# A change to a kernel

A Trainium2 kernel in raw Bass. Each change is traced through the code before it is run; then its result is given, and at the end why.

## The inputs

From the reference program:

~~~python
kernel_name = 'mk_xattn_ffn_d2_seqx_r4_2d2a1c'
~~~

The reference program's inputs, by name, type and shape:

~~~text
x: float32 [8, 256, 256]
ctx_1024: float32 [8, 256, 256]
L0_xattn_igate_w: float32 [8, 768]
L0_xattn_igate_b: float32 [8]
L0_xattn_fgate_w: float32 [8, 768]
L0_xattn_fgate_b: float32 [8]
L0_xattn_norm_w: float32 [256]
L0_ffn_Wg: float32 [256, 32]
L0_ffn_W1: float32 [32, 256, 128]
L0_ffn_W2: float32 [32, 128, 256]
L0_ffn_W3: float32 [32, 256, 128]
L0_ffn_Ws1: float32 [256, 256]
L0_ffn_Ws2: float32 [256, 256]
L0_ffn_Ws3: float32 [256, 256]
L1_xattn_pe: float32 [512, 64]
L1_xattn_W_in: float32 [256, 256]
L1_xattn_b_in: float32 [256]
L1_xattn_g_ln: float32 [256]
L1_xattn_beta_ln: float32 [256]
L1_xattn_Wp1: float32 [64, 320]
L1_xattn_bp1: float32 [320]
L1_xattn_Wp2: float32 [320, 256]
L1_xattn_bp2: float32 [256]
L1_xattn_a: float32 [1]
L1_xattn_g1: float32 [256]
L1_xattn_be1: float32 [256]
L1_xattn_W1a: float32 [256, 512]
L1_xattn_b1a: float32 [512]
L1_xattn_W1b: float32 [512, 256]
L1_xattn_b1b: float32 [256]
L1_xattn_g2: float32 [256]
L1_xattn_be2: float32 [256]
L1_xattn_W2a: float32 [256, 512]
L1_xattn_b2a: float32 [512]
L1_xattn_W2b: float32 [512, 256]
L1_xattn_b2b: float32 [256]
L1_ffn_w_router: float32 [256, 8]
L1_ffn_w_gating: float32 [256, 8]
L1_ffn_w_gate: float32 [8, 256, 1024]
L1_ffn_w_up: float32 [8, 256, 1024]
L1_ffn_w_down: float32 [8, 1024, 256]
~~~

## The kernel

This version passes the check below. Parts that the changes do not touch are left out, as marked.

~~~python
import concourse.bass as bass
from concourse import mybir
from contextlib import ExitStack
F32 = mybir.dt.float32
F32R = mybir.dt.float32r
BF16 = mybir.dt.bfloat16
U32 = mybir.dt.uint32
I32 = mybir.dt.int32
ALU = mybir.AluOpType
ACT = mybir.ActivationFunctionType
AXX = mybir.AxisListType.X
P = 128
B, SEQ, D = 8, 256, 256
NT = B * SEQ // P
# ... lines 15 to 19 left out
BLK = 512
UW = 3 * BLK
EPS = 1e-5
ARENA = 212800 // 64 * 64
U_FA, U_FB, U_L1 = 1, 3, 5
N_L1 = 32
TILES = B * SEQ * TOPK // P + E0
PAIRS = TILES // 2
EW = 3 * D
RING = 6
SLOT = (3, 4, 5, 0, 1, 2)
FAR = float(1 << 20)
U8 = 8
PLAIN = 32
M_FA = 4
# ... lines 35 to 41 stand in the diff
        base = (nc.sbuf_base + 63) // 64 * 64
        ctx.enter_context(nc.sbuf_tensor("arena", [P, ARENA], mybir.dt.uint8))
        top = [base]
        start, end = {}, {}
        def at(name, shape, dt=F32, off=None):
            n = 2 if dt == BF16 else 4
            for s in shape[1:]:
                n *= s
            n = (n + 63) // 64 * 64
            if off is None:
                off = top[0]
                top[0] += n
            start[name], end[name] = off, off + n
            return nc.alloc_sbuf_tensor_at(name, shape, dt, offset=off)
        x = at("x", [P, NT, D])
        dcw = at("dcw", [P, NT, D])
        ya = at("ya", [P, NT, D])
        xn = at("xn", [P, NT, D])
        xTH = at("xTH", [P, 2, NT * P], F32R)
        xTL = at("xTL", [P, 2, NT * P], F32R)
        wS = at("wS", [P, 2, UW])
        wH = at("wH", [P, 2, UW], F32R)
        wL = at("wL", [P, 2, UW], F32R)
        sg = at("sg", [P, 2, 512])
        hF = at("hF", [P, 2, 512])
        hH = at("hH", [P, 2, 512], F32R)
        hL = at("hL", [P, 2, 512], F32R)
        tF = at("tF", [P, 2, 512])
        ident = at("ident", [P, P])
        bcv = at("bcv", [P, 7, D])
        cols = at("cols", [P, 19])
        sc0 = at("sc0", [P, NT, E0])
        sc1 = at("sc1", [P, NT, E0])
        sc2 = at("sc2", [P, NT, E0])
# ... lines 76 to 79 left out
        mv = at("mv", [P, NT, 2])
# ... lines 81 to 95 left out
        wk = at("wk", [P, NT, TOPK])
        idS = at("idS", [P, NT, TOPK], U32)
        idG = at("idG", [P, NT, TOPK], U32)
# ... lines 99 to 102 left out
        tri = at("tri", [P, 2, P], BF16)
# ... lines 104 to 124 left out
        eS = at("eS", [P, 3, EW])
# ... lines 126 to 144 left out
        hC = at("hC", [P, B, 512], F32, start["xn"])
        xnA = at("xnA", [P, 4, D], F32, start["xn"])
        xnB = at("xnB", [P, 4, D], F32, end["xnA"])
        xnL = at("xnL", [P, 4, D], F32, end["xnB"])
        rawA = at("rawA", [P, 2, 2, BLK], F32, start["xTL"])
        fH = at("fH", [P, 2, 2, BLK], F32R, start["eS"])
        fL0 = at("fL0", [P, 2, BLK], F32R, end["xnL"])
        fL1 = at("fL1", [P, 2, BLK], F32R, start["sg"])
        bT = at("bT", [P, 2, D], F32R, start["bcv"])
# ... lines 154 to 168 stand in the diff
        xl = at("xl", [P, 4, 2, D], F32, start["ya"])
        yo = at("yo", [P, 4, 2, D], F32, end["xl"])
        rhH = at("rhH", [P, 2, 2, P], F32R, start["sg"])
        rhL = at("rhL", [P, 2, 2, P], F32R, end["rhH"])
        rs_ = at("rs_", [P, 2, 2, P], F32, start["hF"])
        rh = at("rh", [P, 2, 2, P], F32, end["rs_"])
        cmpt = at("cmpt", [1, TILES, E0], F32, start["dcw"])
        upf = at("upf", [1, PAIRS + 4], F32, end["cmpt"])
        downf = at("downf", [1, PAIRS + 4], F32, end["upf"])
        downw = at("downw", [1, PAIRS + 4], I32, end["downf"])
        lgT = at("lgT", [E0, NT * P], F32, start["vext"])
        yg = at("yg", [P, 4, TOPK, D], F32, start["vext"])
        assert end["yg"] <= end["vext"]
        zn = at("zn", [P, B, 2, D], F32, start["ya"])
# ... lines 183 to 205 left out
        ps = ctx.enter_context(nc.psum_tensor("ps", [P, 8, 512], F32))
        def sem(name):
            return ctx.enter_context(nc.semaphore(name))
# ... lines 209 to 212 left out
        first_loaded = sem("first_loaded")
        inverse_loaded = sem("inverse_loaded")
        filter_moved = sem("filter_moved")
        stage_loaded = [sem("stage0_loaded"), sem("stage1_loaded")]
# ... lines 217 to 267 left out
        xT_copied = sem("xT_copied")
        xT_high = sem("xT_high")
        xT_low = sem("xT_low")
# ... lines 271 to 274 left out
        shifted_done = sem("shifted_done")
        exp_done = sem("exp_done")
        chosen_done = sem("chosen_done")
# ... lines 278 to 287 stand in the diff
        counts_read = sem("counts_read")
        slots_done = sem("slots_done")
        table_done = sem("table_done")
# ... lines 291 to 303 left out
        tM_done = sem("tM_done")
        tHT_done = sem("tHT_done")
        tH_high = sem("tH_high")
# ... lines 307 to 313 stand in the diff
        up_done = sem("up_done")
        silu_done = sem("silu_done")
        mul_done = sem("mul_done")
# ... lines 317 to 320 left out
        evac_done = sem("evac_done")
        block = ctx.enter_context(nc.Block())
        def wait(eng, s, value):
            if not (isinstance(value, int) and value <= 0):
                eng.wait_ge(s, value)
# ... lines 326 to 328 left out
            elif value > 0:
                eng.wait_ge(shared_low, value)
        def pairs_done(k):
# ... lines 332 to 337 stand in the diff
        @block.sync
        def _(sp):
            xv = dram["x"].rearrange("b (h p) d -> p (b h) d", p=P)
            cv = dram["ctx"].rearrange("b (h p) d -> p (b h) d", p=P)
            sp.dma_start(ident[:, :], dram["ident"]).then_inc(const_loaded, 16)
            sp.dma_start(x[:, :, :], xv).then_inc(x_loaded, 16)
            sp.dma_start(cx[:, :, :], cv).then_inc(ctx_loaded, 16)
            for t, n in ((gwt, "gw"), (gbias, "gbias"), (maskT, "maskT"), (bcv, "bcv"), (cols, "cols"), (iot, "iot"), (tilen, "tilen"),
                         (tri, "tri"), (wg0, "wg0"), (wg1, "wg1"), (alog, "alog"), (nl, "nl")):
                sp.dma_start(t[tuple(slice(None) for _ in t.shape)], dram[n]).then_inc(const_loaded, 16)
            def load(u, slot, src, plain=False):
                wait(sp, w_low, u - 1)
                sp.dma_start(blocks(wS, slot, plain), src.rearrange("p (a c) -> p a c", c=BLK)).then_inc(stage_loaded[slot], 16)
            sp.wait_ge(zero_done, 1)
            zv = xs_d.rearrange("(a p c) d -> a p (c d)", p=P, c=UW // D)
            for a in range(TILES * D // UW):
                sp.dma_start(zv[a], qM[:, 6:12, :].rearrange("p i c -> p (i c)")).then_inc(zeros_stored, 16)
            sp.wait_ge(gates_done, 1)
            sp.wait_ge(vext_done, 1)
            for t, n in ((FZ, "fz"), (FW, "fw"), (Win, "win"), (peT, "pet"), (Wp1, "wp1"), (Wp2, "wp2")):
                sp.dma_start(t[tuple(slice(None) for _ in t.shape)], dram[n]).then_inc(conv_loaded, 16)
            sp.wait_ge(pv_done, B * NH)
            sp.dma_start(GI[:, :, :], dram["gi"]).then_inc(inverse_loaded, 16)
            sp.wait_ge(zlin_done, B)
            sp.dma_start(sS[:, :], dram["w0"][0]).then_inc(stage_loaded[0], 16)
            sp.wait_ge(zeros_stored, 16 * (TILES * D // UW))
            sp.wait_ge(filter_moved, 1)
            sp.wait_ge(up_done, 8)
            for i in range(2):
                sp.dma_start(rawA[:, i, :, :], dram["wab"][i].rearrange("p (a c) -> p a c", c=BLK)).then_inc(first_loaded, 16)
            for e in range(E0):
                wait(sp, ew_ready, e - 2)
                sp.dma_start(eS[:, e % 3, :], dram["wr"][e]).then_inc(estage_loaded[e % 3], 16)
            sp.wait_ge(tile_done, TILES + 1)
            for i in range(2):
                sp.dma_start(blocks(wS, 1 - i, True), dram["wab"][2 + i].rearrange("p (a c) -> p a c", c=BLK)).then_inc(stage_loaded[1 - i], 16)
            with sp.Fori(0, N_L1 // 2) as it:
                load(it * 2 + U_L1, 1, dram["w1"][bass.ds(it * 2, 1)].rearrange("a p c -> (a p) c"))
                load(it * 2 + U_L1 + 1, 0, dram["w1"][bass.ds(it * 2 + 1, 1)].rearrange("a p c -> (a p) c"))
            ov = out_d.rearrange("b (h p) d -> p (b h) d", p=P)
            for g in range(4):
                sp.wait_ge(evac_done, 4 * (M_L1 + 4 * N_L1) - 16 + 4 * (g + 1))
                sp.dma_start(ov[:, 4 * g:4 * g + 4, :], x[:, 4 * g:4 * g + 4, :]).then_inc(out_stored, 16)
            sp.wait_ge(out_stored, 64)
        @block.vector
        def _(dve):
            steps = [0]
            def link(ins):
                steps[0] += 1
                ins.then_inc(dve_step, 1)
                dve.wait_ge(dve_step, steps[0])
            lns = [0]
            def layernorm(src, dst, counted=False, between=None):
# ... lines 391 to 397 left out
                dve.tensor_scalar(ve[:, :], mv[:, :, 1], EPS, None, ALU.add).then_inc(var_done, 1)
# ... lines 399 to 412 left out
            def statistics(src, g):
                for n in range(4 * g, 4 * g + 4):
                    last = dve.bn_stats(st[:, n, :], src[:, n, :])
                link(last)
# ... lines 417 to 540 left out
            def evacuate(m, n, g, pair, dst, scale):
                dve.wait_ge(down_done, n + 1)
                wait(dve, evac_done, m * 4)
                for t in range(4):
                    tile = 4 * g + t
                    acc = ps[:, 4 + 2 * pair + t // 2, (t % 2) * 256:(t % 2) * 256 + 256]
# ... lines 547 to 678 left out
            def hidden_low(q, b):
                dve.wait_ge(tH_high, q + 1)
                wait(dve, tile_done, pairs_done(q - 1))
                dve.tensor_tensor(rhL[:, b, :, :], ps[:, 4 + b, 0:D].rearrange("p (t c) -> p t c", t=2), f32(rhH[:, b, :, :]),
                                  ALU.subtract).then_inc(tH_low, 1)
# ... lines 684 to 707 left out
            body(PAIRS // 4 - 1, last=True)
            tile_out(PAIRS - 1, 1, 3, (PAIRS // 4 - 1) * 16)
# ... lines 710 to 756 stand in the diff
                dve.wait_ge(silu_done, n + 1)
# ... lines 758 to 827 stand in the diff
            smb = sm[:, :, :].unsqueeze(3).to_broadcast([P, NT, 2, E1])
            dve.wait_ge(logits_done, 2)
            link(dve.tensor_reduce(sm[:, :, :], l1, AXX, ALU.max))
            link(dve.tensor_tensor(s1, l1, smb, ALU.subtract))
# ... lines 832 to 834 left out
            link(dve.reciprocal(sm[:, :, :], sm[:, :, :]))
# ... lines 836 to 839 left out
            link(dve.reciprocal(sm2[:, :], sm2[:, :]))
# ... lines 841 to 844 left out
            def expert_step(it, local):
                n, b = it * 16 + (8 * U_L1 + local), local % 2
                wait_low(dve, n - 1)
                dve.wait_ge(silu_done, n + 1)
                dve.tensor_tensor(hF[:, b, :], sg[:, b, :], ps[:, 2 + b, :], ALU.mult).then_inc(mul_done, 1)
                dve.wait_ge(mul_done, n + 1 - PLAIN)
                wait(dve, down_done, n - 1)
                dve.tensor_copy(hH[:, b, :], hF[:, b, :]).then_inc(h_high, 1)
            def expert_low(it, local):
                n, b = it * 16 + (8 * U_L1 + local), local % 2
                dve.wait_ge(h_high, n + 1 - PLAIN)
                dve.tensor_tensor(hL[:, b, :], hF[:, b, :], f32(hH[:, b, :]), ALU.subtract).then_inc(h_low, 1)
            def mixed(it, pair, half):
# ... lines 858 to 860 left out
                for t in (2 * half, 2 * half + 1):
                    tile = pair % 4 * 4 + t
                    acc = ps[:, 4 + 2 * (pair % 2) + t // 2, (t % 2) * D:(t % 2) * D + D]
# ... lines 864 to 879 left out
        def _(act):
# ... lines 881 to 942 left out
            def transposed(r, gain=None, offset=None, groups=range(4)):
                for j in range(2 * groups[0], 2 * groups[-1] + 2):
# ... lines 945 to 950 left out
                    else:
                        last = act.activation(tF[:, c, :], ps[:, j % 4, :], ACT.Identity,
                                              scale=cols[:, gain + c:gain + c + 1], bias=cols[:, offset + c:offset + c + 1])
# ... lines 954 to 958 left out
            def split_high(u, slot, loaded, plain=False):
                act.wait_ge(stage_loaded[slot], loaded)
                wait(act, down_done, (u - 1) * 8)
                act.activation(blocks(wH, slot, plain), blocks(wS, slot, plain), ACT.Copy).then_inc(w_high, 1)
# ... lines 963 to 1015 left out
            def hidden_high(q, b):
                act.wait_ge(tHT_done, q + 1)
                wait(act, tile_done, pairs_done(q - 1))
                act.activation(rhH[:, b, :, :], ps[:, 4 + b, 0:D].rearrange("p (t c) -> p t c", t=2), ACT.Copy).then_inc(tH_high, 1)
            act.wait_ge(scattered, 64 * 16)
            act.wait_ge(evac_done, 4 * M_FA)
# ... lines 1022 to 1042 left out
                body(it)
            body(PAIRS // 4 - 1, last=True)
            store_pair(PAIRS - 2, 2)
# ... lines 1046 to 1123 stand in the diff
            act.wait_ge(shifted_done, 2)
            s1 = sc0[:, :, 0:16]
            act.activation(s1, s1, ACT.Exp).then_inc(exp_done, 1)
            def experts(it, last):
                for local in range(16):
                    silu(it * 16 + (8 * U_L1 + local), local % 2, PLAIN)
                    if local == 2:
                        split_high(it * 2 + (U_L1 + 1), 0, it * 16 + 16 * (U_L1 // 2 + 1))
                    if local == 10 and not last:
                        split_high(it * 2 + (U_L1 + 2), 1, it * 16 + 16 * (U_L1 // 2 + 1))
# ... lines 1134 to 1137 left out
        def _(pool):
            steps = [0]
            def link(ins):
                steps[0] += 1
                ins.then_inc(pool_step, 1)
                pool.wait_ge(pool_step, steps[0])
# ... lines 1144 to 1192 left out
            def split_low(u, slot, plain=False):
                pool.wait_ge(w_high, u + 1)
                pool.tensor_tensor(blocks(wL, slot, plain), blocks(wS, slot, plain), f32(blocks(wH, slot, plain)),
                                   ALU.subtract).then_inc(w_low, 1)
            def low(n, b):
                pool.wait_ge(h_high, n + 1)
                pool.tensor_tensor(hL[:, b, :], hF[:, b, :], f32(hH[:, b, :]), ALU.subtract).then_inc(h_low, 1)
            def split_expert(e):
                high, low_ = eHL[:, SLOT[e % RING], 0, :], eHL[:, SLOT[e % RING], 1, :]
                if e >= RING:
                    pool.wait_ge(tile_done, pool.value_load(ptab[0:1, e - RING:e - RING + 1], min_val=1, max_val=TILES + 1))
                pool.wait_ge(estage_loaded[e % 3], e // 3 * 16 + 16)
                pool.tensor_tensor(high, eS[:, e % 3, :], zcol[:, :].to_broadcast([P, EW]), ALU.add).then_inc(ew_high, 1)
                pool.wait_ge(ew_high, e + 1)
                pool.tensor_tensor(low_, eS[:, e % 3, :], f32(high), ALU.subtract).then_inc(ew_ready, 1)
            low_parts(0)
            pool.wait_ge(w_high, 1)
            pool.tensor_tensor(sL[:, :], sS[:, :], f32(sH[:, :]), ALU.subtract).then_inc(w_low, 1)
            pool.wait_ge(zeros_stored, 16 * (TILES * D // UW))
            def scatter(count):
                for _ in range(count):
# ... lines 1214 to 1216 left out
                    pool.indirect_dma_start(xs_d, bass.IndirectOffsetOnAxis(ap=idS[:, n, k:k + 1], axis=0), xn[:, n, :], None,
                                            bounds_check=TILES * P - 1, oob_is_err=False).then_inc(scattered, 16)
# ... lines 1219 to 1222 left out
            pool.wait_ge(evac_done, 4 * M_FA)
            for e in range(E0):
                if e == 3:
# ... lines 1226 to 1262 stand in the diff
                if not last:
                    split_low(it * 2 + (U_L1 + 2), 1)
            with pool.Fori(0, N_L1 // 2 - 1) as it:
                experts(it, False)
            experts(N_L1 // 2 - 1, True)
        @block.tensor
        def _(pe):
            pe.wait_ge(const_loaded, 13 * 16)
            pe.wait_ge(ctx_loaded, 16)
            for j in range(16):
                src, g, c = (cx, xn)[j // 8], j % 8 // 2, j % 2
                wait(pe, mixT_copied, j - 3)
                if src is xn:
# ... lines 1276 to 1380 left out
            def up(n, local, u, slot, muls):
# ... lines 1382 to 1387 left out
                for half in range(2 if muls is not None else 1):
                    q = 0
                    for k in range(2):
                        col = half * BLK + k * D + c * P
# ... lines 1392 to 1396 left out
            def down(n, local, m, slot, pair, opens, closes):
# ... lines 1398 to 1401 left out
                for t in range(4):
                    o = ps[:, 4 + 2 * pair + t // 2, (t % 2) * D:(t % 2 + 1) * D]
                    col = 2 * BLK + c * D
# ... lines 1405 to 1516 left out
            tile_down(PAIRS - 1, 1, wrap)
            def turn(kind, g):
                i = TURNS.index((kind, g))
# ... lines 1520 to 1528 stand in the diff
            def ffn_up(kind, g, c):
                n = FIRST + 4 * BLOCKS.index((kind, g)) + c
                if c == 0:
                    pe.wait_ge(xT_low, 8 + 2 * TURNS.index((kind, g)) + 2)
                    pe.wait_ge(w_low, 3 if kind == "A" else 5)
                pe.wait_ge(silu_done, n - 1)
                q = 0
                for k in range(2):
                    col = k * D + c % 2 * P
                    if kind == "A":
                        high, low = wH[:, 1 - c // 2, col:col + P], wL[:, 1 - c // 2, col:col + P]
                    else:
                        high, low = fH[:, c // 2, 0, col:col + P], (fL0, fL1)[c // 2][:, 0, col:col + P]
                    for w, v in ((high, xTH), (low, xTH), (high, xTL)):
                        last = pe.matmul(ps[:, n % 2, :], w, v[:, k, g * 512:(g + 1) * 512], start=q == 0, stop=q == 5)
                        q += 1
                last.then_inc(up_done, 1)
            def ffn_down(kind, g, c):
                pos = BLOCKS.index((kind, g))
                n = FIRST + 4 * pos + c
                wait_low(pe, n + 1)
                if c == 0:
                    pe.wait_ge(evac_done, 4 * (M_FA + pos - 1))
                    pe.wait_ge(bias_ready, 1)
                col = c % 2 * D
                if kind == "A":
                    high, low = (w[:, 1 - c // 2, 2 * BLK + col:2 * BLK + col + D] for w in (wH, wL))
                else:
                    high, low = fH[:, c // 2, 1, col:col + D], (fL0, fL1)[c // 2][:, 1, col:col + D]
                for t in range(4):
                    o = ps[:, 4 + 2 * (pos % 2) + t // 2, (t % 2) * D:(t % 2 + 1) * D]
                    if c == 0:
                        pe.matmul(o, oT[:, :], bT[:, "AB".index(kind), :], start=t % 2 == 0, stop=False, skip_group_check=True)
                    for q, (h, w) in enumerate(((hH, high), (hL, high), (hH, low))):
                        last = pe.matmul(o, h[:, n % 2, t * P:(t + 1) * P], w, start=False, stop=(c == 3 and q == 2),
                                         skip_group_check=True)
                last.then_inc(down_done, 1)
# ... lines 1566 to 1606 stand in the diff
            logits(3, 1, wg1H, wg1L, 16)
            def expert_up(it, local):
                up(it * 16 + (8 * U_L1 + local), local, it * 2 + (U_L1 + local // 8), 1 - local // 8, PLAIN)
            def expert_down(it, local):
                down(it * 16 + (8 * U_L1 + local), local, it * 8 + (M_L1 + local // 2), 1 - local // 8, local // 2 % 2,
# ... lines 1612 to 1625 left out
def constants(np):
# ... lines 1627 to 1642 left out
    tri = np.stack([(t < s) * 1.0, np.ones((P, P))], 1)
    nl = -np.stack([2 * p, 2 * (p + P), 2 * p + 1, 2 * (p + P) + 1], 1)
    f = np.float32
    return {"ident": np.eye(P).astype(f), "fz": forward(p).astype(f), "fw": fw.astype(f), "gi": gfull.astype(f),
            "maskT": mask, "tri": tri, "nl": nl.astype(f), "iot": np.tile(np.arange(E0), (P, 1)).astype(f),
# ... lines 1648 to 1654 left out
    I = {k: np.asarray(v) for k, v in inputs.items()}
# ... lines 1656 to 1659 left out
    A = constants(np)
# ... lines 1661 to 1692 left out
    A = {k: np.ascontiguousarray(v) for k, v in A.items()}
# ... lines 1694 to 1698 left out
~~~

## The check

Each version is built for the chip and then run in the instruction-level simulator with its race detector on. The run must end, and the outputs must be finite and agree with the reference within bounds. A version can fail by a data race, a semaphore race, a deadlock, NaN or inf, wrong values, a read of memory that it has not written, or a refusal by the build. The simulator fills memory that was never written with NaN and refuses most reads of bytes that still belong to an earlier tile.

## Change 1, to the kernel above

~~~diff
--- before.py
+++ after.py
@@ -35,7 +35,8 @@
 M_L1 = M_FA + 8
 FIRST = 8
 BLOCKS = (("A", 0), ("A", 1), ("B", 0), ("A", 2), ("B", 1), ("A", 3), ("B", 2), ("B", 3))
-TURNS = (("A", 0), ("A", 1), ("B", 0), ("A", 2), ("B", 1), ("L", 0), ("A", 3), ("B", 2), ("L", 1), ("B", 3), ("L", 2), ("L", 3))
+TURNS = (("A", 0), ("A", 1), ("B", 0), ("A", 2), ("B", 1), ("A", 3), ("L", 0), ("B", 2), ("B", 3), ("L", 1), ("L", 2), ("L", 3))
+YG = 6
 def build(nc, dram, out_d):
     ctx = ExitStack()
     with ctx:
@@ -154,15 +155,12 @@
         oT = at("oT", [P, P], F32R, start["tri"])
         bf = at("bf", [P, 2, D], F32R, start["sc1"])
         bh = at("bh", [P, 2, D], F32, start["sc3"])
-        v8 = at("v8", [P, 8], F32, start["sc2"])
-        h8 = at("h8", [P, 8], F32, end["v8"])
-        y8 = at("y8", [P, 8], F32, end["h8"])
-        u8 = at("u8", [P, 8], F32, end["y8"])
-        scA = at("scA", [P, NT], F32, end["u8"])
-        ofA = at("ofA", [P, NT], F32, end["scA"])
-        scN = at("scN", [P, 3, NT], F32, end["ofA"])
-        ofN = at("ofN", [P, 3, NT], F32, end["scN"])
-        assert end["fH"] <= end["eS"] and end["fL0"] <= end["xn"] and end["ofN"] <= end["sc2"] and end["oT"] <= end["tri"]
+        vA = at("vA", [P, 2, NT], F32, start["sc2"])
+        scl = at("scl", [P, 4, NT], F32, end["vA"])
+        ofs = at("ofs", [P, 4, NT], F32, end["scl"])
+        cb = at("cb", [P, 8], F32, end["ofs"])
+        half = at("half", [P, 2, 4], F32, end["cb"])
+        assert end["fH"] <= end["eS"] and end["fL0"] <= end["xn"] and end["half"] <= end["sc2"] and end["oT"] <= end["tri"]
         eHL = at("eHL", [P, RING, 2, EW], F32R, start["wS"])
         assert end["eHL"] <= end["wL"]
         eFlat = eHL[:, :, :, :].rearrange("p r a c -> p (r a c)")
@@ -278,10 +276,14 @@
         counts_done = sem("counts_done")
         cw_done = sem("cw_done")
         bias_ready = sem("bias_ready")
+        bias_moved = sem("bias_moved")
+        half_set = sem("half_set")
+        columns_ready = sem("columns_ready")
+        spread = {k: sem("spread" + k) for k in "ABL"}
+        rooted = {k: sem("rooted" + k) for k in "ABL"}
         scaled = {k: sem("scaled" + k) for k in "ABL"}
         normed = {k: sem("normed" + k) for k in "ABL"}
         block_added = sem("block_added")
-        rows_made = sem("rows_made")
         residual_added = sem("residual_added")
         xs_d = nc.dram_tensor("slots_in", (TILES * P, D), F32, kind="Internal").ap()
         ys_d = nc.dram_tensor("slots_out", (TILES * P, D), F32, kind="Internal").ap()
@@ -307,7 +309,7 @@
         tH_low = sem("tH_low")
         tY_done = sem("tY_done")
         tile_done = sem("tile_done")
-        gathered = [sem(f"gathered{i}") for i in range(4)]
+        gathered = [sem(f"gathered{i}") for i in range(YG)]
         combined = sem("combined")
         w_high = sem("w_high")
         w_low = sem("w_low")
@@ -332,6 +334,9 @@
             return 0 if isinstance(k, int) and k <= 0 else k * 2 + 1
         def f32(ap):
             return ap.bitcast(F32)
+        def slot_rows(n):
+            i = n % YG
+            return yg[:, i, :, :] if i < 4 else ya[:, 4 * i - 8:4 * i - 4, :]
         def blocks(t, slot, plain):
             v = t[:, slot, :].rearrange("p (a c) -> p a c", c=BLK)
             return v[:, 0:3:2, :] if plain else v
@@ -710,47 +715,39 @@
             def turn(kind, g):
                 return TURNS.index((kind, g))
             def combine(n):
-                dve.wait_ge(gathered[n % 4], 64 * (n // 4 + 1))
+                dve.wait_ge(gathered[n % YG], 64 * (n // YG + 1))
                 for k in range(TOPK):
-                    last = dve.scalar_tensor_tensor(x[:, n, :], yg[:, n % 4, k, :], wk[:, n, k:k + 1], x[:, n, :], ALU.mult, ALU.add)
+                    last = dve.scalar_tensor_tensor(x[:, n, :], slot_rows(n)[:, k, :], wk[:, n, k:k + 1], x[:, n, :], ALU.mult, ALU.add)
                     if k < TOPK - 1:
                         link(last)
                 last.then_inc(combined, 1)
-            def inverse_root(w):
-                v, h, y, u = v8[:, 0:w], h8[:, 0:w], y8[:, 0:w], u8[:, 0:w]
-                link(dve.tensor_scalar(h.bitcast(I32), v.bitcast(I32), 1, None, ALU.logical_shift_right))
-                link(dve.tensor_scalar(y.bitcast(I32), h.bitcast(I32), -1.0, 1597463007.0, ALU.mult, ALU.add))
-                for _ in range(3):
-                    link(dve.tensor_tensor(u, y, y, ALU.mult))
-                    link(dve.scalar_tensor_tensor(u, u, -0.5, v, ALU.mult, ALU.mult))
-                    link(dve.scalar_tensor_tensor(y, u, 1.5, y, ALU.add, ALU.mult))
-            def scales(kind, src, g):
+            def spreads(kind, g):
                 r = slice(4 * g, 4 * g + 4)
-                j = "ABL".index(kind)
-                statistics(src, g)
+                if kind == "A":
+                    dve.wait_ge(combined, 4 * g + 4)
+                statistics(ya if kind == "B" else x, g)
                 for n in range(4 * g, 4 * g + 4):
                     last = dve.bn_aggr(mv[:, n, :], st[:, n, :])
                 link(last)
-                link(dve.tensor_scalar(v8[:, 0:4], mv[:, r, 1], EPS, None, ALU.add))
+                last = dve.tensor_scalar(vA[:, 0, r], mv[:, r, 1], EPS, None, ALU.add)
                 if kind == "A":
-                    link(dve.reciprocal(u8[:, 0:4], v8[:, 0:4]))
-                    link(dve.tensor_tensor(u8[:, 0:4], u8[:, 0:4], mv[:, r, 1], ALU.mult))
-                    link(dve.tensor_scalar(v8[:, 4:8], u8[:, 0:4], EPS, None, ALU.add))
-                    inverse_root(8)
-                    dve.tensor_copy(scA[:, r], y8[:, 0:4])
-                    dve.tensor_tensor(scN[:, j, r], y8[:, 0:4], y8[:, 4:8], ALU.mult)
-                    link(dve.scalar_tensor_tensor(ofA[:, r], mv[:, r, 0], -1.0, y8[:, 0:4], ALU.mult, ALU.mult))
-                    dve.tensor_tensor(ofN[:, j, r], ofA[:, r], y8[:, 4:8], ALU.mult).then_inc(scaled[kind], 1)
+                    last = dve.tensor_scalar(vA[:, 1, r], mv[:, r, 1], 1.0 + EPS, EPS * EPS, ALU.mult, ALU.add)
+                last.then_inc(spread[kind], 1)
+                dve.wait_ge(spread[kind], g + 1)
+            def scales(kind, g):
+                r = slice(4 * g, 4 * g + 4)
+                dve.wait_ge(rooted[kind], g + 1)
+                if kind == "A":
+                    dve.scalar_tensor_tensor(ofs[:, 0:2, r], mv[:, r, 0].unsqueeze(1).to_broadcast([P, 2, 4]), -1.0, scl[:, 0:2, r],
+                                             ALU.mult, ALU.mult).then_inc(scaled[kind], 1)
                 else:
-                    inverse_root(4)
-                    dve.tensor_copy(scN[:, j, r], y8[:, 0:4])
-                    dve.scalar_tensor_tensor(ofN[:, j, r], mv[:, r, 0], -1.0, y8[:, 0:4], ALU.mult, ALU.mult).then_inc(scaled[kind], 1)
+                    j = 1 + "ABL".index(kind)
+                    dve.scalar_tensor_tensor(ofs[:, j, r], mv[:, r, 0], -1.0, scl[:, j, r], ALU.mult, ALU.mult).then_inc(scaled[kind], 1)
                 dve.wait_ge(scaled[kind], g + 1)
             def turned_low(kind, g):
                 for c in range(2):
                     dve.wait_ge(xT_copied, 8 + 2 * turn(kind, g) + c + 1)
-                    src = ps[:, 2 + c, :] if kind == "L" else tF[:, c, :]
-                    dve.tensor_tensor(xTL[:, c, g * 512:(g + 1) * 512], src, f32(xTH[:, c, g * 512:(g + 1) * 512]),
+                    dve.tensor_tensor(xTL[:, c, g * 512:(g + 1) * 512], ps[:, 2 + c, :], f32(xTH[:, c, g * 512:(g + 1) * 512]),
                                       ALU.subtract).then_inc(xT_low, 1)
             def ffn_low(kind, g, c):
                 n = FIRST + 4 * BLOCKS.index((kind, g)) + c
@@ -758,70 +755,136 @@
                 dve.tensor_tensor(hL[:, n % 2, :], hF[:, n % 2, :], f32(hH[:, n % 2, :]), ALU.subtract).then_inc(h_low, 1)
             def block_out(kind, g):
                 pos = BLOCKS.index((kind, g))
-                dst = ya if kind == "A" else x
                 dve.wait_ge(down_done, FIRST + 4 * pos + 4)
-                if kind == "A":
-                    dve.wait_ge(rows_made, 4 * g + 4)
-                else:
+                if kind == "B":
                     dve.wait_ge(residual_added, g + 1)
                 for t in range(4):
+                    n = 4 * g + t
                     acc = ps[:, 4 + 2 * (pos % 2) + t // 2, (t % 2) * D:(t % 2 + 1) * D]
-                    dve.tensor_tensor(dst[:, 4 * g + t, :], acc, dst[:, 4 * g + t, :], ALU.add).then_inc(evac_done, 1)
+                    if kind == "A":
+                        dve.scalar_tensor_tensor(ya[:, n, :], x[:, n, :], scl[:, 0, n:n + 1], acc, ALU.mult, ALU.add).then_inc(evac_done, 1)
+                    else:
+                        dve.tensor_tensor(x[:, n, :], acc, x[:, n, :], ALU.add).then_inc(evac_done, 1)
                 dve.wait_ge(evac_done, 4 * (M_FA + pos + 1))
-                if kind == "A":
-                    t = ya[:, 4 * g:4 * g + 4, :]
-                    dve.tensor_tensor(t, t, dcw[:, 4 * g:4 * g + 4, :], ALU.mult).then_inc(block_added, 1)
-                    dve.wait_ge(block_added, g + 1)
-                    scales("B", ya, g)
-                else:
-                    scales("L", x, g)
+            def gated(g):
+                for n in range(4 * g, 4 * g + 4):
+                    dve.scalar_tensor_tensor(ya[:, n, :], ya[:, n, :], ofs[:, 0, n:n + 1], dcw[:, n, :], ALU.add, ALU.mult).then_inc(block_added, 1)
+                dve.wait_ge(block_added, 4 * g + 4)
+            def weight_low(kind, i):
+                raw, high, low, gain = {"A": (rawA[:, i, :, :], blocks(wH, 1 - i, True), blocks(wL, 1 - i, True), 0),
+                                        "B": (blocks(wS, 1 - i, True), fH[:, i, :, :], (fL0, fL1)[i], 4)}[kind]
+                dve.wait_ge(w_high, 1 + 2 * "AB".index(kind) + i + 1)
+                for k in range(2):
+                    c = slice(k * D, (k + 1) * D)
+                    dve.scalar_tensor_tensor(low[:, 0, c], raw[:, 0, c], cols[:, gain + k:gain + k + 1], f32(high[:, 0, c]), ALU.mult, ALU.subtract)
+                dve.tensor_tensor(low[:, 1, :], raw[:, 1, :], f32(high[:, 1, :]), ALU.subtract).then_inc(w_low, 1)
             link(dve.tensor_copy(bf[:, :, :], bcv[:, 0:2, :]))
             link(dve.tensor_tensor(bh[:, :, :], bcv[:, 0:2, :], f32(bf[:, :, :]), ALU.subtract))
             link(dve.tensor_scalar(bh[:, :, :], bh[:, :, :], ident[:, 1:2], None, ALU.mult))
             link(dve.scalar_tensor_tensor(bT[:, :, :], f32(bf[:, :, :]), ident[:, 0:1], bh[:, :, :], ALU.mult, ALU.add))
             dve.tensor_tensor(oT[:, :], ident[:, 0:1].to_broadcast([P, P]), ident[:, 1:2].to_broadcast([P, P]), ALU.add).then_inc(bias_ready, 1)
             dve.wait_ge(bias_ready, 1)
-            for n in range(4):
-                combine(n)
-            dve.wait_ge(combined, 4)
-            scales("A", x, 0)
-            dve.wait_ge(w_low, 3)
+            weight_low("A", 0)
+            weight_low("A", 1)
+            combine(0)
+            combine(1)
+            weight_low("B", 0)
+            weight_low("B", 1)
+            dve.wait_ge(bias_moved, 1)
+            dve.tensor_tensor(cb[:, :], ps[:, 1, 0:8], cols[:, 8:16], ALU.add).then_inc(columns_ready, 1)
+            combine(2)
+            combine(3)
+            spreads("A", 0)
+            scales("A", 0)
+            combine(4)
             turned_low("A", 0)
-            for g in range(4):
-                later = [4 * g + 4 + t for t in range(4)] if g < 3 else []
-                for n in later[0:2]:
-                    combine(n)
-                ffn_low("A", g, 0)
-                ffn_low("A", g, 1)
-                if g >= 1:
-                    turned_low("B", g - 1)
-                for n in later[2:3]:
-                    combine(n)
-                ffn_low("A", g, 2)
-                if g >= 2:
-                    turned_low("L", g - 2)
-                ffn_low("A", g, 3)
-                for n in later[3:4]:
-                    combine(n)
-                if g >= 1:
-                    ffn_low("B", g - 1, 0)
-                block_out("A", g)
-                if g >= 1:
-                    ffn_low("B", g - 1, 1)
-                    ffn_low("B", g - 1, 2)
-                if later:
-                    dve.wait_ge(combined, 4 * g + 8)
-                    scales("A", x, g + 1)
-                if g >= 1:
-                    ffn_low("B", g - 1, 3)
-                    block_out("B", g - 1)
-                if later:
-                    turned_low("A", g + 1)
+            combine(5)
+            ffn_low("A", 0, 0)
+            combine(6)
+            ffn_low("A", 0, 1)
+            combine(7)
+            ffn_low("A", 0, 2)
+            spreads("A", 1)
+            ffn_low("A", 0, 3)
+            scales("A", 1)
+            block_out("A", 0)
+            turned_low("A", 1)
+            gated(0)
+            spreads("B", 0)
+            ffn_low("A", 1, 0)
+            scales("B", 0)
+            ffn_low("A", 1, 1)
+            combine(8)
+            ffn_low("A", 1, 2)
+            ffn_low("A", 1, 3)
+            turned_low("B", 0)
+            combine(9)
+            block_out("A", 1)
+            ffn_low("B", 0, 0)
+            combine(10)
+            ffn_low("B", 0, 1)
+            combine(11)
+            spreads("A", 2)
+            ffn_low("B", 0, 2)
+            scales("A", 2)
+            ffn_low("B", 0, 3)
+            gated(1)
+            spreads("B", 1)
+            turned_low("A", 2)
+            scales("B", 1)
+            ffn_low("A", 2, 0)
+            combine(12)
+            ffn_low("A", 2, 1)
+            combine(13)
+            block_out("B", 0)
+            ffn_low("A", 2, 2)
+            ffn_low("A", 2, 3)
+            turned_low("B", 1)
+            combine(14)
+            block_out("A", 2)
+            ffn_low("B", 1, 0)
+            combine(15)
+            spreads("A", 3)
+            ffn_low("B", 1, 1)
+            scales("A", 3)
+            gated(2)
+            ffn_low("B", 1, 2)
+            spreads("B", 2)
+            ffn_low("B", 1, 3)
+            scales("B", 2)
+            turned_low("A", 3)
+            spreads("L", 0)
+            block_out("B", 1)
+            ffn_low("A", 3, 0)
+            scales("L", 0)
+            ffn_low("A", 3, 1)
+            spreads("L", 1)
+            turned_low("L", 0)
+            ffn_low("A", 3, 2)
+            ffn_low("A", 3, 3)
+            turned_low("B", 2)
+            block_out("A", 3)
+            ffn_low("B", 2, 0)
+            gated(3)
+            spreads("B", 3)
+            ffn_low("B", 2, 1)
+            scales("B", 3)
+            ffn_low("B", 2, 2)
+            scales("L", 1)
+            ffn_low("B", 2, 3)
             turned_low("B", 3)
+            block_out("B", 2)
+            ffn_low("B", 3, 0)
+            spreads("L", 2)
+            ffn_low("B", 3, 1)
+            turned_low("L", 1)
+            scales("L", 2)
+            ffn_low("B", 3, 2)
+            ffn_low("B", 3, 3)
             turned_low("L", 2)
-            for c in range(4):
-                ffn_low("B", 3, c)
             block_out("B", 3)
+            spreads("L", 3)
+            scales("L", 3)
             turned_low("L", 3)
             l1 = ps[:, 4, 0:NT * 16].rearrange("p (n a e) -> p n a e", n=NT, a=2)
             s1 = sc0[:, :, 0:16].rearrange("p n (a e) -> p n a e", a=2)
@@ -1046,78 +1109,95 @@
             store_pair(PAIRS - 1, 3)
             def normalise(kind, g):
                 src, dst = {"A": (x, xnA), "B": (ya, xnB), "L": (x, xnL)}[kind]
-                j = "ABL".index(kind)
+                j = 1 + "ABL".index(kind)
                 act.wait_ge(scaled[kind], g + 1)
                 if g:
                     act.wait_ge(xT_done, 8 + 2 * TURNS.index((kind, g - 1)) + 2)
                 for t in range(4):
                     n = 4 * g + t
-                    act.activation(dst[:, t, :], src[:, n, :], ACT.Identity, scale=scN[:, j, n:n + 1],
-                                   bias=ofN[:, j, n:n + 1]).then_inc(normed[kind], 1)
-            def residual_rows(g):
-                for n in range(4 * g, 4 * g + 4):
-                    act.activation(ya[:, n, :], x[:, n, :], ACT.Identity, scale=scA[:, n:n + 1], bias=ofA[:, n:n + 1]).then_inc(rows_made, 1)
+                    act.activation(dst[:, t, :], src[:, n, :], ACT.Identity, scale=scl[:, j, n:n + 1],
+                                   bias=ofs[:, j, n:n + 1]).then_inc(normed[kind], 1)
             def turned(kind, g):
                 i = TURNS.index((kind, g))
-                older = [q for q in range(i) if TURNS[q][0] != "L"]
                 for c in range(2):
                     act.wait_ge(xT_done, 8 + 2 * i + c + 1)
-                    high = xTH[:, c, g * 512:(g + 1) * 512]
-                    if kind == "L":
-                        act.activation(high, ps[:, 2 + c, :], ACT.Identity).then_inc(xT_copied, 1)
-                    else:
-                        gain, offset = (0, 2) if kind == "A" else (4, 6)
-                        scale, bias = cols[:, gain + c:gain + c + 1], cols[:, offset + c:offset + c + 1]
-                        act.wait_ge(xT_low, 8 + 2 * older[-1] + c + 1 if older else 8)
-                        act.activation(tF[:, c, :], ps[:, 2 + c, :], ACT.Identity, scale=scale, bias=bias)
-                        act.activation(high, ps[:, 2 + c, :], ACT.Identity, scale=scale, bias=bias).then_inc(xT_copied, 1)
+                    act.activation(xTH[:, c, g * 512:(g + 1) * 512], ps[:, 2 + c, :], ACT.Identity).then_inc(xT_copied, 1)
             def ffn_silu(kind, g, c):
                 n = FIRST + 4 * BLOCKS.index((kind, g)) + c
-                col = (8 if kind == "A" else 12) + c
+                col = (0 if kind == "A" else 4) + c
                 act.wait_ge(up_done, n + 1)
                 wait_low(act, n - 1)
-                act.activation(hF[:, n % 2, :], ps[:, n % 2, :], ACT.Silu, bias=cols[:, col:col + 1])
+                act.activation(hF[:, n % 2, :], ps[:, n % 2, :], ACT.Silu, bias=cb[:, col:col + 1])
                 act.wait_ge(down_done, n - 1)
-                act.activation(hH[:, n % 2, :], ps[:, n % 2, :], ACT.Silu, bias=cols[:, col:col + 1]).then_inc(silu_done, 1)
+                act.activation(hH[:, n % 2, :], ps[:, n % 2, :], ACT.Silu, bias=cb[:, col:col + 1]).then_inc(silu_done, 1)
+            def weight_high(kind, i):
+                raw, high, gain = {"A": (rawA[:, i, :, :], blocks(wH, 1 - i, True), 0),
+                                   "B": (blocks(wS, 1 - i, True), fH[:, i, :, :], 4)}[kind]
+                for k in range(2):
+                    c = slice(k * D, (k + 1) * D)
+                    act.activation(high[:, 0, c], raw[:, 0, c], ACT.Identity, scale=cols[:, gain + k:gain + k + 1])
+                act.activation(high[:, 1, :], raw[:, 1, :], ACT.Copy).then_inc(w_high, 1)
             act.wait_ge(first_loaded, 32)
             act.wait_ge(tile_done, TILES + 1)
             for i in range(2):
-                act.activation(blocks(wH, 1 - i, True), rawA[:, i, :, :], ACT.Copy).then_inc(w_high, 1)
+                weight_high("A", i)
+            for i in range(2):
+                act.wait_ge(stage_loaded[1 - i], 16 + 16 * i)
+                weight_high("B", i)
             normalise("A", 0)
             turned("A", 0)
-            residual_rows(0)
-            for g in range(4):
-                ffn_silu("A", g, 0)
-                ffn_silu("A", g, 1)
-                if g >= 1:
-                    turned("B", g - 1)
-                ffn_silu("A", g, 2)
-                if g >= 2:
-                    turned("L", g - 2)
-                ffn_silu("A", g, 3)
-                if g == 0:
-                    for i in range(2):
-                        act.wait_ge(stage_loaded[1 - i], 16 + 16 * i)
-                        act.activation(fH[:, i, :, :], blocks(wS, 1 - i, True), ACT.Copy).then_inc(w_high, 1)
-                if g >= 1:
-                    ffn_silu("B", g - 1, 0)
-                    ffn_silu("B", g - 1, 1)
-                normalise("B", g)
-                if g >= 1:
-                    ffn_silu("B", g - 1, 2)
-                    ffn_silu("B", g - 1, 3)
-                if g < 3:
-                    normalise("A", g + 1)
-                    turned("A", g + 1)
-                    residual_rows(g + 1)
-                if g >= 1:
-                    normalise("L", g - 1)
+            act.wait_ge(columns_ready, 1)
+            for c in range(4):
+                ffn_silu("A", 0, c)
+            normalise("A", 1)
+            turned("A", 1)
+            ffn_silu("A", 1, 0)
+            ffn_silu("A", 1, 1)
+            normalise("B", 0)
+            ffn_silu("A", 1, 2)
+            ffn_silu("A", 1, 3)
+            turned("B", 0)
+            ffn_silu("B", 0, 0)
+            ffn_silu("B", 0, 1)
+            ffn_silu("B", 0, 2)
+            ffn_silu("B", 0, 3)
+            normalise("A", 2)
+            turned("A", 2)
+            ffn_silu("A", 2, 0)
+            normalise("B", 1)
+            ffn_silu("A", 2, 1)
+            ffn_silu("A", 2, 2)
+            ffn_silu("A", 2, 3)
+            turned("B", 1)
+            ffn_silu("B", 1, 0)
+            ffn_silu("B", 1, 1)
+            normalise("A", 3)
+            ffn_silu("B", 1, 2)
+            ffn_silu("B", 1, 3)
+            turned("A", 3)
+            ffn_silu("A", 3, 0)
+            normalise("L", 0)
+            ffn_silu("A", 3, 1)
+            turned("L", 0)
+            normalise("B", 2)
+            ffn_silu("A", 3, 2)
+            ffn_silu("A", 3, 3)
+            turned("B", 2)
+            ffn_silu("B", 2, 0)
+            ffn_silu("B", 2, 1)
+            normalise("B", 3)
+            ffn_silu("B", 2, 2)
+            ffn_silu("B", 2, 3)
             turned("B", 3)
+            normalise("L", 1)
+            ffn_silu("B", 3, 0)
+            ffn_silu("B", 3, 1)
+            turned("L", 1)
+            normalise("L", 2)
+            split_high(U_L1, 1, 16 * (U_L1 // 2))
+            ffn_silu("B", 3, 2)
+            ffn_silu("B", 3, 3)
             turned("L", 2)
-            for c in range(4):
-                ffn_silu("B", 3, c)
-                if c == 1:
-                    split_high(U_L1, 1, 16 * (U_L1 // 2))
             normalise("L", 3)
             turned("L", 3)
             copy_logits(1, 16)
@@ -1226,37 +1306,53 @@
                     pool.wait_ge(prod_dve, 8)
                     pool.wait_ge(zF_done, 8)
                 split_expert(e)
-            for i in range(2):
-                pool.wait_ge(w_high, 2 + i)
-                pool.tensor_tensor(blocks(wL, 1 - i, True), rawA[:, i, :, :], f32(blocks(wH, 1 - i, True)), ALU.subtract).then_inc(w_low, 1)
             pool.wait_ge(slots_done, TOPK + 1)
             for i in range(4):
                 pool.wait_ge(tile_stored[i], PAIRS // 4 * 16)
             def gather(n):
-                wait(pool, combined, n - 3)
+                wait(pool, combined, n - YG + 1)
                 for k in range(TOPK):
-                    pool.indirect_dma_start(yg[:, n % 4, k, :], None, ys_d, bass.IndirectOffsetOnAxis(ap=idG[:, n, k:k + 1], axis=0),
-                                            bounds_check=TILES * P - 1, oob_is_err=False).then_inc(gathered[n % 4], 16)
+                    pool.indirect_dma_start(slot_rows(n)[:, k, :], None, ys_d, bass.IndirectOffsetOnAxis(ap=idG[:, n, k:k + 1], axis=0),
+                                            bounds_check=TILES * P - 1, oob_is_err=False).then_inc(gathered[n % YG], 16)
             def add_residual(g):
-                pool.wait_ge(block_added, g + 1)
+                pool.wait_ge(block_added, 4 * g + 4)
                 t = x[:, 4 * g:4 * g + 4, :]
                 pool.tensor_tensor(t, t, ya[:, 4 * g:4 * g + 4, :], ALU.add).then_inc(residual_added, 1)
-            def second_low(i):
-                pool.wait_ge(w_high, 4 + i)
-                pool.tensor_tensor((fL0, fL1)[i][:, :, :], blocks(wS, 1 - i, True), f32(fH[:, i, :, :]), ALU.subtract).then_inc(w_low, 1)
-            for n in range(4):
+            def root(kind, g):
+                r = slice(4 * g, 4 * g + 4)
+                pool.wait_ge(spread[kind], g + 1)
+                if kind == "A":
+                    pool.tensor_tensor(scl[:, 0:2, r], vA[:, 0:2, r], half[:, :, :], ALU.pow).then_inc(rooted[kind], 1)
+                else:
+                    pool.tensor_tensor(scl[:, 1 + "ABL".index(kind), r], vA[:, 0, r], half[:, 0, :], ALU.pow).then_inc(rooted[kind], 1)
+            pool.memset(half[:, :, :], -0.5).then_inc(half_set, 1)
+            for n in range(6):
                 gather(n)
-            for n in range(4, 8):
+            pool.wait_ge(half_set, 1)
+            root("A", 0)
+            for n in range(6, 10):
                 gather(n)
-            for i in range(2):
-                second_low(i)
-            for g in range(4):
-                if g:
-                    add_residual(g - 1)
-                if g < 2:
-                    for n in range(4 * g + 8, 4 * g + 12):
-                        gather(n)
+            root("A", 1)
+            gather(10)
+            gather(11)
+            root("B", 0)
+            add_residual(0)
+            gather(12)
+            gather(13)
+            root("A", 2)
+            gather(14)
+            gather(15)
+            root("B", 1)
+            add_residual(1)
+            root("A", 3)
+            root("B", 2)
+            add_residual(2)
+            root("L", 0)
+            root("L", 1)
+            root("B", 3)
             add_residual(3)
+            root("L", 2)
+            root("L", 3)
             split_low(U_L1, 1)
             def experts(it, last):
                 split_low(it * 2 + (U_L1 + 1), 0)
@@ -1520,9 +1616,7 @@
                 src = {"A": xnA, "B": xnB, "L": xnL}[kind]
                 pe.wait_ge(normed[kind], 4 * g + 4)
                 for c in range(2):
-                    pe.wait_ge(xT_copied, 8 + 2 * (i - 1) + c + 1 if i else 8)
-                    if i and TURNS[i - 1][0] == "L":
-                        pe.wait_ge(xT_low, 8 + 2 * (i - 1) + c + 1)
+                    pe.wait_ge(xT_low, 8 + 2 * (i - 1) + c + 1 if i else 8)
                     for t in range(4):
                         last = pe.transpose(ps[:, 2 + c, t * P:(t + 1) * P], src[:, t, c * P:(c + 1) * P], ident[:, :])
                     last.then_inc(xT_done, 1)
@@ -1566,41 +1660,43 @@
             pe.wait_ge(tM_done, PAIRS)
             pe.wait_ge(tH_low, PAIRS)
             pe.wait_ge(tY_done, PAIRS)
+            def column_bias(kind, raw, offset):
+                for c in range(4):
+                    o = ps[:, 1, 4 * "AB".index(kind) + c:4 * "AB".index(kind) + c + 1]
+                    for k in range(2):
+                        col = k * D + c % 2 * P
+                        last = pe.matmul(o, raw[c // 2][:, 0, col:col + P], cols[:, offset + k:offset + k + 1], start=k == 0, stop=k == 1)
+                return last
+            def block(kind, g, following, between=None):
+                ffn_up(kind, g, 0)
+                ffn_up(kind, g, 1)
+                if between:
+                    turn(*between)
+                ffn_up(kind, g, 2)
+                ffn_down(kind, g, 0)
+                ffn_up(kind, g, 3)
+                ffn_down(kind, g, 1)
+                if following:
+                    turn(*following)
+                ffn_down(kind, g, 2)
+                ffn_down(kind, g, 3)
+            pe.wait_ge(first_loaded, 32)
+            column_bias("A", [rawA[:, 0, :, :], rawA[:, 1, :, :]], 2)
+            for i in range(2):
+                pe.wait_ge(stage_loaded[1 - i], 16 + 16 * i)
+            column_bias("B", [blocks(wS, 1, True), blocks(wS, 0, True)], 6).then_inc(bias_moved, 1)
             turn("A", 0)
-            for g in range(4):
-                ffn_up("A", g, 0)
-                ffn_up("A", g, 1)
-                if g >= 1:
-                    turn("B", g - 1)
-                ffn_up("A", g, 2)
-                ffn_down("A", g, 0)
-                if g >= 2:
-                    turn("L", g - 2)
-                ffn_up("A", g, 3)
-                ffn_down("A", g, 1)
-                if g >= 1:
-                    ffn_up("B", g - 1, 0)
-                ffn_down("A", g, 2)
-                if g >= 1:
-                    ffn_up("B", g - 1, 1)
-                ffn_down("A", g, 3)
-                if g >= 1:
-                    ffn_up("B", g - 1, 2)
-                    ffn_down("B", g - 1, 0)
-                    ffn_up("B", g - 1, 3)
-                    for c in range(1, 4):
-                        ffn_down("B", g - 1, c)
-                if g < 3:
-                    turn("A", g + 1)
-            turn("B", 3)
+            pe.wait_ge(columns_ready, 1)
+            block("A", 0, None)
+            turn("A", 1)
+            block("A", 1, ("B", 0))
+            block("B", 0, ("A", 2))
+            block("A", 2, ("B", 1))
+            block("B", 1, ("A", 3))
+            block("A", 3, ("B", 2), ("L", 0))
+            block("B", 2, ("B", 3))
+            block("B", 3, None, ("L", 1))
             turn("L", 2)
-            ffn_up("B", 3, 0)
-            ffn_up("B", 3, 1)
-            ffn_up("B", 3, 2)
-            ffn_down("B", 3, 0)
-            ffn_up("B", 3, 3)
-            for c in range(1, 4):
-                ffn_down("B", 3, c)
             turn("L", 3)
             pe.wait_ge(evac_done, 4 * M_L1)
             pe.wait_ge(xT_low, 32)
~~~

### Trace

1. Hunks in order.
   - Constants: `TURNS` is reordered and `YG = 6` is added.
   - SBUF overlays on `sc2`: `vA`, `scl`, `ofs`, `cb`, `half` replace `v8`…`ofN`.
   - Semaphores: `bias_moved`, `half_set`, `columns_ready`, `spread`, `rooted` are added, `rows_made` goes, `gathered` has six entries.
   - `slot_rows`: gather slots 4 and 5 are rows 8-11 and 12-15 of `ya`.
   - Vector: roots leave for gpsimd, residual rows fold into `block_out`/`gated`, `weight_low` arrives with gains folded in, and the schedule is flat.
   - Scalar: `weight_high` scales by the gain, `turned` loses its affine, and `cb` is the silu bias.
   - Gpsimd: weight low parts go; `root` by `ALU.pow` and a new gather order arrive.
   - Tensor: `turn` waits on `xT_low`; `column_bias` reads `rawA`, `wS` and `cols` and writes PSUM bank 1; `block` sets the order.

2. Turn order. The vector `turned_low` calls run A0, A1, B0, A2, B1, A3, L0, B2, B3, L1, L2, L3. The scalar `turned` calls run the same. The tensor side gives A0, A1, B0 inside block A1, A2 inside B0, B1, A3, L0 as `between` of A3, B2 as its `following`, B3, L1, L2, L3. All match `TURNS`, so the `xT_done`, `xT_copied` and `xT_low` counts agree.

3. Overlay space. `vA` 128 bytes, `scl` 256, `ofs` 256, `cb` 64 padded, `half` 64 padded: 768. The old set was 4×64 + 64 + 64 + 192 + 192 = 768. The assert on `end["half"]` sees the same end.

4. Algebra. The old second root was of var/(var+EPS)+EPS, multiplied by the first root. The product is (var·(1+EPS)+EPS²)^-0.5, which is what `1.0 + EPS, EPS * EPS` feeds into `vA[:, 1, r]`. The residual offset moves to `gated`, which forms (ya + ofs)·dcw after x·scl + acc. That equals the old value. Column bias W·offset plus `cols[:, 8:16]` replaces the old affine offset, and the gain goes into the weights.

5. Do gather slots 4 and 5 collide with block output in `ya`? Gathers 4, 5, 10 and 11 use them. `yo` also occupies the upper 8192 bytes of `ya`, but every gather follows all four `tile_stored[i]` waits. `combine(10)` and `combine(11)` precede `spreads("A", 2)`, which waits `combined` 12, ahead of `block_out("A", 2)` and `block_out("A", 3)`. `block_out("A", 0)` and `("A", 1)` write rows 0-7. Gather 10 waits `combined` 5, so slot 4 has been read. Closed.

6. Can gpsimd and vector block each other? Gathers 6-9 need `combined` 1-4, reached before `spreads("A", 0)`. `root("A", 1)` needs eight combines, whose gathers precede it. Gathers 10 and 11 precede `root("B", 0)`. Gathers 12 and 13 need 7 and 8. `root("A", 2)` needs 12 combines, and gathers to 11 are issued. Gathers 14 and 15 need 9 and 10. The later roots follow `spreads` B1, A3, B2, L0, L1, B3, L2, L3, and the vector runs them in that order. `add_residual(1)` needs `block_added` 8 from `gated(1)`, earlier than `spreads("A", 3)`. No cycle.

7. Can tensor, scalar and vector block? Middle trip, block B0 (n = 16..19): up 3 and down 1 are issued before turn A2. Scalar `ffn_silu("B", 0, 3)` needs `down_done` 18, which down 1 (n = 17) supplies. `normalise("A", 2)` then needs `scales("A", 2)`, which follows `ffn_low("B", 0, 2)`. In block A3, turn L0 follows up 1, scalar reaches `normalise("L", 0)` after silu 0, and `scales("L", 0)` follows `ffn_low("A", 3, 0)`. No cycle.

8. Is `vA` or `mv` rewritten too early? For each group, `spreads("B", g)` follows `scales("A", g)` and `spreads("L", g)` follows `scales("B", g)`; each `scales` waits `rooted`. Closed.

9. `rawA` lies over `xTL[:, 0, :]`. Its readers are now scalar, vector and tensor. `turned_low("A", 0)`, the first overwrite, comes after `dve.wait_ge(bias_moved, 1)`, and the increment sits on the last tensor matmul after the A columns. Closed for `rawA`.

10. Bank 1: `column_bias` writes columns 0-7, start on k=0 and accumulate on k=1, one column closed before the next starts. The Trainium skill's PSUM page says `first_mm` clears bits and not data, so finished columns survive. The next writer of bank 1, `ffn_up("A", 0, 1)`, comes after `columns_ready`. Earlier readers of bank 1 are in lines left out; `tM_done`, `tH_low` and `tY_done` are waited first.

11. `wS` has the same new kind of reader: `column_bias("B", [blocks(wS, 1, True), blocks(wS, 0, True)], 6)`. Who overwrites `wS` next? Sync, in the loop's `load`, first trip it = 0: `load(it * 2 + U_L1, 1, ...)` has u = 5, slot 1, and its one wait is `wait(sp, w_low, u - 1)`, which is `w_low` ≥ 4. Counts of `w_low`: `sL` 1, `weight_low("A", 0)` 2, `("A", 1)` 3, `("B", 0)` 4, `("B", 1)` 5. So the DMA into all of `wS` slot 1 may start when `weight_low("B", 0)` finishes.

12. Does that increment imply the tensor reads are over? Before it, vector waits `w_high` 2, 3 and 4 from scalar and `gathered` from gpsimd DMAs for combines 0 and 1. Scalar's `weight_high` waits only `first_loaded`, `tile_done` and `stage_loaded`. Gathers wait earlier tile stores. None waits `bias_moved`, whose one wait is on vector after `weight_low("B", 1)`. On sync, after the second stage loads, nothing but `w_low` is waited. So eight matmuls reading `wS` slots 1 and 0 are unordered with the loads: slot 1 at `w_low` 4, slot 0 with u = 6 at `w_low` 5. The Trainium skill's architecture page says engines run in parallel and synchronise only through semaphores, so no implicit order exists. In the version before, the readers of these raw blocks were the scalar split and `second_low`, both covered by `w_low`.

13. Remaining places. `fH` is over `eS` and is now written before the first block; whether every expert's split has been read by then depends partly on left-out tensor lines. `ALU.pow` on a gpsimd `tensor_tensor` with all-SBUF operands: the Trainium skill does not say it is illegal. `half` is set by memset and waited through `half_set` before its first use.

14. Weighing: counts, turn order, overlay lifetimes and algebra hold. The tensor read of `wS` against sync's reload has no ordering path on any schedule, though a late DMA might leave the values right. The forecast is a data race on `wS` slot 1 between `column_bias("B", …)` and `load(5, 1, …)`, with slot 0 next. The possible `eS` question and the `pow` operand rank below it.

Verdict before the run: it fails with a data race (chance of passing: 17 in 100).

### Result

The version failed with a data race.

~~~text
RaceCondition: Single-core race (core 0)
WRITE(wS_55) without proper synchronization with prior op READ(wS_55) which is PE instruction #2166, but this WRITE is only synchronized with PE instructions through #2155. The current op is SDMA packets on HWDGE queue of SP (qSPDynamicHW) engines 0,1,2,3,4,5,6,7,8,9,10,11,12,13,14,15 (#75 on engine 0).
Prior Instruction I-12760 :  PE Matmult out=[dt.float32@ps_set+517:[[4096, 128], [1, 1]]] in=[dt.float32@cols_65_set+6:[[19, 128], [1, 1]], dt.float32@wS_55_set+1664:[[3072, 128], [1, 128]]] start_tensor_calc=True stop_tensor_calc=False tile_size=(128, 128) tile_position=(0, 0) 
Current Instruction I-318 :  SP DMACopy out=[dt.float32@wS_55_set+1536:[[3072, 128], [1, 1536]], R64[SP_bcreg0_lo:SP_bcreg0_hi]] in=[dt.float32@in_w1_set:R[SP_tmp_316][[1536, 128], [1, 1536]], R64[SP_bcreg0_lo:SP_bcreg0_hi]] queue=qSPDynamicHW mode=Copy oob_is_err=True cce_op=AluOpType.bypass single_packet=False ant_dge_precooked=True  update:S[stage1_loaded]+=16
~~~

## Trying a fix

Step 12 found it: PE #2166 reads `wS_55` at 1664 (slot 1) into `ps` 517, column 5, while SP's write at 1536 knows PE only through #2155. One sync wait on `bias_moved` before the loop covers slots 1 and 0.

~~~diff
--- before.py
+++ after.py
@@ -377,4 +377,5 @@
             for i in range(2):
                 sp.dma_start(blocks(wS, 1 - i, True), dram["wab"][2 + i].rearrange("p (a c) -> p a c", c=BLK)).then_inc(stage_loaded[1 - i], 16)
+            sp.wait_ge(bias_moved, 1)
             with sp.Fori(0, N_L1 // 2) as it:
                 load(it * 2 + U_L1, 1, dram["w1"][bass.ds(it * 2, 1)].rearrange("a p c -> (a p) c"))
~~~

The increment sits on the last `column_bias` matmul, so both slots are read before any reload is issued. The stage loads that this matmul needs are issued ahead of the wait, so no cycle forms. No count changes. The remaining risk is a later fault that the race hid: the flat schedule, the left-out lines or the `ALU.pow` values. The printed orders give no sign of one. Chance of passing: 80 in 100.

The patched version passed the check.

The run confirms that the added wait closes the reported pair; the patched version was not run on a chip. It cures the fault and keeps all of the change. The wait also covers slot 0, whose reload no run reported. Slot 1's reload now waits for the slot 0 matmuls too. By the printed lines, moving vector's `dve.wait_ge(bias_moved, 1)` above `weight_low("B", 0)` would also order both reloads, since `w_low` 4 and 5 would then follow it; that was not run.

## Why change 1 failed

A wait on a count protects a buffer only from the readers whose completion that count implies. On the first trip `wait(sp, w_low, u - 1)` stands for vector's low parts and what they waited for, not for `column_bias`, the reader that the change added; that follows from the printed increments and from engines being ordered only through semaphores.

A chip has the same gap; an early DMA would give wrong column biases.

The trace in hindsight. The trace's forecast was right. Steps 11 and 12 decided it, with the pair and slot that the message bears out; the count of `w_low` follows from the printed lines, since the message gives no semaphore value.

Step 12's "eight matmuls" for kind "B" recounts as four columns times two k.

Steps 10 and 13 left doubts resting on left-out lines: earlier readers of bank 1, and the last reads of `eS` before `fH`. Step 13 also left `ALU.pow` on gpsimd open. The patched version keeps all three unchanged, so the check accepts them; for `pow` on a chip this settles nothing.

To carry over. When a change gives a buffer a reader on another engine than the one that next overwrites it, or that issues the DMA which does, list, count by count, what the waits passed before that overwrite imply. At least one of them, directly or through waits on other engines, must imply that the new reader has finished.
